# A change to a kernel

A Trainium2 kernel in raw Bass. Each change is traced through the code before it is run; then its result is given, and at the end why.

## The inputs

From the reference program:

~~~python
kernel_name = 'mk_adaln_d1_jaxref_r8_88c12a'
_drawn_inputs = setup_inputs
def setup_inputs(seed: int=0):
    np.random.seed(seed)
    _w = jnp.asarray
    def _L0_attn_setup():
        import math
        import jax, jax.numpy as jnp
        import numpy as np
        B, T, D = (2, 256, 256)
        NH, NKV = (32, 8)
        HD = D // NH
        key = jax.random.key(seed)
        kx, kq, kk, kv, ko = jax.random.split(key, 5)
        s = 1.0 / math.sqrt(D)
        return {'x': jax.random.normal(kx, (B, T, D), dtype=jnp.float32), 'wq': jax.random.normal(kq, (D, NH * HD), dtype=jnp.float32) * s, 'wk': jax.random.normal(kk, (D, NKV * HD), dtype=jnp.float32) * s, 'wv': jax.random.normal(kv, (D, NKV * HD), dtype=jnp.float32) * s, 'wo': jax.random.normal(ko, (NH * HD, D), dtype=jnp.float32) * s}
    _L0_attn_in = _L0_attn_setup()
    def _L0_ffn_setup():
        import jax, jax.numpy as jnp
        import numpy as np
        TOP_K = 4
        key = jax.random.key(seed)
        ks = jax.random.split(key, 8)
        B, S, D, E, H, HS = (2, 256, 256, 16, 128, 512)
        scaled = lambda k, shape, fan: jax.random.normal(k, shape, jnp.float32) * fan ** (-0.5)
        return {'x': jax.random.normal(ks[0], (B, S, D), jnp.float32), 'w_router': scaled(ks[1], (D, E), D), 'we1': scaled(ks[2], (E, D, H), D), 'we3': scaled(ks[3], (E, D, H), D), 'we2': scaled(ks[4], (E, H, D), H), 'ws1': scaled(ks[5], (D, HS), D), 'ws3': scaled(ks[6], (D, HS), D), 'ws2': scaled(ks[7], (HS, D), HS)}
    _L0_ffn_in = _L0_ffn_setup()
    _L0_c = _w((lambda *s: np.random.randn(*s).astype(np.float32) * 0.05)(2, 256))
    _L0_wmod = _w((lambda *s: np.random.randn(*s).astype(np.float32) * 0.05)(256, 6 * 256) * 256 ** (-0.5))
    _d = {'L0_attn_x': _L0_attn_in['x'], 'L0_attn_wq': _L0_attn_in['wq'], 'L0_attn_wk': _L0_attn_in['wk'], 'L0_attn_wv': _L0_attn_in['wv'], 'L0_attn_wo': _L0_attn_in['wo'], 'L0_ffn_w_router': _L0_ffn_in['w_router'], 'L0_ffn_we1': _L0_ffn_in['we1'], 'L0_ffn_we3': _L0_ffn_in['we3'], 'L0_ffn_we2': _L0_ffn_in['we2'], 'L0_ffn_ws1': _L0_ffn_in['ws1'], 'L0_ffn_ws3': _L0_ffn_in['ws3'], 'L0_ffn_ws2': _L0_ffn_in['ws2'], 'L0_c': _L0_c, 'L0_wmod': _L0_wmod}
    _x0 = _d['L0_attn_x']
    _d['L0_attn_x'] = jax.random.normal(jax.random.fold_in(jax.random.key(seed), 1), (2, 1024, 256), dtype=_x0.dtype)
    del _x0
    return _d
def setup_inputs(seed=0):
    import zlib
    import numpy as np
    out = dict(_drawn_inputs(seed))
    spreads = {}
    factors = {}
    for name, (base, spread) in spreads.items():
        noise = np.random.default_rng([zlib.crc32(name.encode()), seed]).standard_normal(out[name].shape)
        drawn = base * np.exp(spread * noise) if base else spread * noise
        out[name] = jnp.asarray(drawn.astype(out[name].dtype))
    for name, factor in factors.items():
        out[name] = (out[name] * factor).astype(out[name].dtype)
    return out
~~~

## The kernel

This version passes the check below. Parts that the changes do not touch are left out, as marked.

~~~python
from contextlib import ExitStack
import concourse.bass as bass
from concourse import mybir
F32 = mybir.dt.float32
F32R = mybir.dt.float32r
BF16 = mybir.dt.bfloat16
U32 = mybir.dt.uint32
ALU = mybir.AluOpType
ACT = mybir.ActivationFunctionType
AX = mybir.AxisListType
P = 128
B, T, D = 2, 1024, 256
NH, NKV, HD = 32, 8, 8
REP = NH // NKV
DC = D // P
TT = 512
TJ = TT // P
NT = B * T // P
GROUPS = B * NKV
TC = T // P
E, H, HS, TOPK = 16, 128, 512, 4
NE = E + HS // H
NEARLY = 8
NLATE = NE - NEARLY
WCOLS = DC * 2 * H + D
W13 = DC * 2 * H
EPS = 1e-5
# ... lines 28 to 37 left out
        n, key, part = i + 1, 0, 0
# ... lines 39 to 47 left out
UNITS = max_units()
# ... lines 49 to 55 left out
class Chain:
    def __init__(self, eng, sem, start):
        self.eng, self.sem, self.count, self.start = eng, sem, 0, start
    def link(self, ins):
        self.count += 1
        ins.then_inc(self.sem, 1)
        self.eng.wait_ge(self.sem, self.start + self.count)
def block_kernel(nc, x_in, wq_in, wk_in, wv_in, wo_in, wr_in, we1_in, we3_in, we2_in,
                 ws1_in, ws3_in, ws2_in, c_in, wmod_in, out):
    q_dram = nc.dram_tensor("q_parts", (2, GROUPS * REP * HD, T), F32, kind="Internal").ap()
    k_dram = nc.dram_tensor("k_parts", (2, GROUPS * HD, T), F32, kind="Internal").ap()
    y_dram = nc.dram_tensor("y_sums", (GROUPS, P, T), F32, kind="Internal").ap()
    r_dram = nc.dram_tensor("row_reciprocals", (B, NH, T), F32, kind="Internal").ap()
    x_view = x_in.rearrange("b (n p) d -> p (b n) d", p=P)
    out_view = out.rearrange("b (n p) d -> p (b n) d", p=P)
    whole = ExitStack()
    with whole:
        def sb(stack, name, shape, dt):
            return stack.enter_context(nc.sbuf_tensor(name, shape, dt))
        def sem(name):
            return whole.enter_context(nc.semaphore(name))
        psum = whole.enter_context(nc.psum_tensor("psum", [P, 8, 512], F32))
        bank = [psum[:, i, :] for i in range(8)]
        x_sb = sb(whole, "x_sb", [P, NT, D], F32)
        w_hi = sb(whole, "w_hi", [P, NEARLY, WCOLS], F32R)
        w_lo = sb(whole, "w_lo", [P, NEARLY, WCOLS], F32R)
        gate = sb(whole, "gate", [P, 2, B, D], F32)
        modc = sb(whole, "modc", [P, B, 2, DC, 2], F32)
        ident = sb(whole, "ident", [P, P], F32)
# ... lines 85 to 114 stand in the diff
        ka, kb = [[sb(attn, f"{n}{k}", [P, T], F32R) for k in range(2)] for n in ("ka", "kb")]
        v_all = sb(attn, "v_all", [P, GROUPS, TC, HD], F32)
        pro = ExitStack()
        wq_sb = sb(pro, "wq_sb", [P, DC, NH * HD], F32)
        wk_sb = sb(pro, "wk_sb", [P, DC, NKV * HD], F32)
        wv_sb = sb(pro, "wv_sb", [P, DC, NKV * HD], F32)
        wmod_sb = sb(pro, "wmod_sb", [P, DC, 6 * D], F32)
        c_sb = sb(pro, "c_sb", [P, DC, B], F32)
# ... lines 123 to 133 stand in the diff
        var1, sqrt1, xn1 = sem("var1_ready"), sem("sqrt1_done"), sem("xn1_ready")
# ... lines 135 to 144 stand in the diff
                sp.dma_start(c_sb[:, :, 0], c_in[0, :].rearrange("(c p) -> p c", p=P),
                             allow_slow_non_contiguous=True).then_inc(c_in_s, 16)
# ... lines 147 to 204 stand in the diff
                pe.wait_ge(wmod_s, 16)
# ... lines 206 to 215 stand in the diff
                        for kc in range(DC):
                            last = pe.matmul(bank[6 + g][:, b * D:(b + 1) * D], c_rep[:, kc, b, :],
# ... lines 218 to 300 stand in the diff
        v_aug = sb(core, "v_aug", [P, 2, TC, 32], F32)
        y_sb = sb(core, "y_sb", [P, 2, TT], F32)
        max_parts = sb(core, "max_parts", [P, REP, TC, PARTS], F32)
        neg_max = sb(core, "neg_max", [P, 2, REP * TC], F32)
        neg_max_f = sb(core, "neg_max_f", [P, REP * TC], F32)
        neg_max_t = sb(core, "neg_max_t", [2 * REP * TC, P], F32)
        w_raw = sb(core, "w_raw", [P, 2, WCOLS], F32)
        causal = sb(core, "causal", [P, P], BF16)
        ident4 = sb(core, "ident4", [P, REP, P], BF16)
        unit_bank, sum_bank = (4, 5, 6), 7
        qa_in, qb_in, raw_in = [[sem(f"{n}_{k}") for k in range(2)] for n in ("qa_loaded", "qb_loaded", "raw_loaded")]
        row_in, y_out = [[sem(f"{n}_{k}") for k in range(2)] for n in ("max_rows_loaded", "sums_out")]
        consts2, v_aug_s, parts_set = sem("consts2_ready"), sem("v_aug_ready"), sem("max_parts_set")
        unit_full, unit_free = sem("unit_full"), sem("unit_free")
        negm_done, negt_full, negt_done = sem("neg_max_done"), sem("neg_max_t_full"), sem("neg_max_t_done")
        st_full, p_full, p_masked, pv_done = sem("scores_full"), sem("probs_full"), sem("probs_masked"), sem("pv_done")
        y_done, hi2, lo2, d2 = sem("sums_copied"), sem("w_high_done"), sem("w_low_done"), sem("dve_chain2")
# ... lines 318 to 330 left out
        def load_expert(eng, raw, w1, w3, w2, loaded):
            cols = raw[:, 0:W13].rearrange("p (c w h) -> p c w h", c=DC, w=2)
# ... lines 333 to 352 left out
        with nc.Block() as block:
# ... lines 354 to 530 left out
            def _(dve):
                def unit(it, par, u):
# ... lines 533 to 535 left out
                    dve.tensor_reduce(out=max_parts[:, h0:h0 + nh, i, part],
                                      in_=bank[unit_bank[u % NB]][:, 0:nh * w].rearrange("p (k w) -> p k w", k=nh),
                                      axis=AX.X, op=ALU.max).then_inc(unit_free, 1)
                    if u == NU - 1:
                        dve.wait_ge(unit_free, NU * (group + 1))
                        wait_if(dve, negm_done, group)
                        chain = Chain(dve, d2, 2 * group)
                        chain.link(dve.tensor_reduce(out=neg_max_f[:], in_=max_parts[:].rearrange("p h i a -> p (h i) a"),
                                                     axis=AX.X, op=ALU.max, negate=True))
                        wait_if(dve, negt_full, group)
                        chain.link(dve.tensor_copy(neg_max[:, 0, :].bitcast(F32R), neg_max_f[:]))
                        dve.tensor_tensor(out=neg_max[:, 1, :].bitcast(F32R), in0=neg_max_f[:], in1=neg_max[:, 0, :],
                                          op=ALU.subtract).then_inc(negm_done, 1)
                def period(it, par, last=0, weights=True):
                    for s in range(NSTEP):
                        for at in ahead(it, par, s, last):
                            unit(*at)
                dve.memset(max_parts[:], LEAST).then_inc(parts_set, 1)
                for par in range(2):
                    dve.memset(kb[par][PROD:STACK, :].bitcast(F32), 1.0).then_inc(parts_set, 1)
                dve.wait_ge(parts_set, 3)
                for u in range(NU):
                    unit(0, 0, u)
                for u in range(AHEAD):
                    unit(0, 1, u)
                periods(dve, period)
        core.close()
        attn.close()
        moe = ExitStack()
        h2_hi = sb(moe, "h2_hi", [P, DC, B * T], F32R)
        h2_lo = sb(moe, "h2_lo", [P, DC, B * T], F32R)
        CWR = 3 * E
        cw_t = sb(moe, "cw_t", [CWR, B * T], BF16)
# ... lines 569 to 618 stand in the diff
                          allow_small_or_imprecise_dtypes=True).then_inc(consts3, 1)
                pool.memset(sel[:], 0.0).then_inc(consts3, 1)
                pool.wait_ge(consts3, 2)
                for part in range(3):
# ... lines 623 to 736 stand in the diff
        wl_raw = sb(moe, "wl_raw", [P, WCOLS], F32)
        mid = sb(moe, "mid", [P, 2, TT], F32)
        g_hi = sb(moe, "g_hi", [P, 2, TT], F32R)
        g_lo = sb(moe, "g_lo", [P, 2, TT], F32R)
        wl_in, wl_hi_s, wl_lo_s = sem("late_w_loaded"), sem("late_w_high"), sem("late_w_low")
        up_full, silu_done, mult_done, cw_full, cw_used = sem("up_full"), sem("silu_done"), sem("mult_done"), sem("cw_full"), sem("cw_used")
        ghi_done, glo_done, down_done = sem("g_high_done"), sem("g_low_done"), sem("down_done")
        y_read, fin_done, o_out, d4 = sem("y_read"), sem("out_ready"), sem("out_written"), sem("dve_chain4")
        def weights(e):
            return (w_hi[:, e, :], w_lo[:, e, :]) if e < NEARLY else (wl_hi[:, e - NEARLY, :], wl_lo[:, e - NEARLY, :])
        with nc.Block() as block:
            @block.sync
            def _(sp):
                for k in range(NLATE):
                    e = NEARLY + k
                    if k:
                        sp.wait_ge(wl_lo_s, k)
                    if e < E:
                        load_expert(sp, wl_raw[:], we1_in[e], we3_in[e], we2_in[e], wl_in)
                    else:
                        cols = slice((e - E) * H, (e - E + 1) * H)
                        load_expert(sp, wl_raw[:], ws1_in[:, cols], ws3_in[:, cols], ws2_in[cols, :], wl_in)
                with sp.Fori(0, B * T // TT) as t:
                    sp.wait_ge(fin_done, t + 2)
                    sp.dma_start(out_view[:, bass.ds(t * TJ, TJ), :], x_sb[:, bass.ds(t * TJ, TJ), :]).then_inc(o_out, 16)
# ... lines 762 to 880 left out
~~~

## The check

Each version is built for the chip and then run in the instruction-level simulator with its race detector on. The run must end, and the outputs must be finite and agree with the reference within bounds. A version can fail by a data race, a semaphore race, a deadlock, NaN or inf, wrong values, a read of memory that it has not written, or a refusal by the build. The simulator fills memory that was never written with NaN and refuses most reads of bytes that still belong to an earlier tile.

## Change 1, to the kernel above

~~~diff
--- before.py
+++ after.py
@@ -85,30 +85,30 @@
         ident_b = sb(whole, "ident_b", [P, P], BF16)
         wo_sb = sb(whole, "wo_sb", [P, DC, D], F32)
         wr_sb = sb(whole, "wr_sb", [P, DC, E], F32)
-        stats = sb(whole, "stats", [P, TJ, 6], F32)
-        mv = sb(whole, "mv", [P, TJ, 2], F32)
-        sd = sb(whole, "sd", [P, TJ], F32)
-        rstd = sb(whole, "rstd", [P, TJ], F32)
+        stats = sb(whole, "stats", [P, NT, 6], F32)
+        mv = sb(whole, "mv", [P, NT, 2], F32)
+        sd = sb(whole, "sd", [P, NT], F32)
+        rstd = sb(whole, "rstd", [P, NT], F32)
         def settled(eng):
             eng.sem_inc(passed, 1)
         passed = sem("passed")
-        def layer_norm(dve, link, sqrt_ready, sqrt_done, count, tile, xn):
+        def moments(dve, link, tile):
             settled(dve)
             for j in range(TJ):
-                ins = dve.bn_stats(stats[:, j, :], x_sb[:, tile + j, :])
-                if j == TJ - 1:
-                    link(ins)
+                ins = dve.bn_stats(stats[:, tile + j, :], x_sb[:, tile + j, :])
+            link(ins)
             settled(dve)
             for j in range(TJ):
-                ins = dve.bn_aggr(mv[:, j, :], stats[:, j, :])
-                if j == TJ - 1:
-                    link(ins)
+                ins = dve.bn_aggr(mv[:, tile + j, :], stats[:, tile + j, :])
+            link(ins)
+        def deviations(dve, link, sqrt_ready, sqrt_done):
             dve.tensor_scalar(sd[:, :], mv[:, :, 1], EPS, None, ALU.add).then_inc(sqrt_ready, 1)
-            dve.wait_ge(sqrt_done, count)
+            dve.wait_ge(sqrt_done, 1)
             link(dve.reciprocal(rstd[:, :], sd[:, :]))
+        def normalise(dve, tile, xn):
             for j in range(TJ):
-                ins = dve.tensor_scalar(xn[:, j, :], x_sb[:, tile + j, :], mv[:, j, 0:1],
-                                        rstd[:, j:j + 1], ALU.subtract, ALU.mult)
+                ins = dve.tensor_scalar(xn[:, j, :], x_sb[:, tile + j, :], mv[:, tile + j, 0:1],
+                                        rstd[:, bass.ds(tile + j, 1)], ALU.subtract, ALU.mult)
             return ins
         attn = ExitStack()
         qa, qb = [[sb(attn, f"{n}{k}", [P, REP, T], F32R) for k in range(2)] for n in ("qa", "qb")]
@@ -123,11 +123,13 @@
         c_rep = sb(pro, "c_rep", [P, DC, B, P], F32)
         g_sign = sb(pro, "g_sign", [P, 2, B, D], F32)
         g_size = sb(pro, "g_size", [P, 2, B, D], F32)
-        xn = sb(pro, "xn", [P, TJ, D], F32)
-        h_t = sb(pro, "h_t", [P, DC, TT], F32)
-        q_parts = sb(pro, "q_parts_sb", [P, 2, DC, TT], F32)
-        k_parts = sb(pro, "k_parts_sb", [NKV * HD, 2, TT], F32)
-        c_in_s, wmod_s, x_s, wqkv_s = sem("c_loaded"), sem("wmod_loaded"), sem("x_loaded"), sem("wqkv_loaded")
+        xn = sb(pro, "xn", [P, 2, TJ, D], F32)
+        h_t = sb(pro, "h_t", [P, 2, DC, TT], F32)
+        w_hi_flat, w_lo_flat = [w[:].rearrange("p e n -> p (e n)") for w in (w_hi, w_lo)]
+        q_parts = w_hi_flat[:, 0:4 * DC * TT].rearrange("p (k a m t) -> p k a m t", k=2, a=2, m=DC)
+        k_parts = w_lo_flat[0:NKV * HD, 0:4 * TT].rearrange("p (k a t) -> p k a t", k=2, a=2)
+        c_in_s, wmod_s, wqkv_s = sem("c_loaded"), sem("wmod_loaded"), sem("wqkv_loaded")
+        x_s = [sem(f"x_loaded_{k}") for k in range(2)]
         consts_s, c_silu, c_repd = sem("consts_ready"), sem("c_silu"), sem("c_repeated")
         modc_mm, gate_mm, mod_done = sem("modc_mm"), sem("gate_mm"), sem("mod_done")
         d1 = sem("dve_chain1")
@@ -135,10 +137,11 @@
         xt_full, ht_ready = sem("xt_full"), sem("ht_ready")
         q_full, k_full, v_full = sem("q_full"), sem("k_full"), sem("v_full")
         hi_done, lo_done, v_done = sem("qk_high_done"), sem("qk_low_done"), sem("v_done")
-        q_out, k_out = sem("q_out"), sem("k_out")
+        qk_out = [sem(f"qk_out_{k}") for k in range(2)]
+        OUTS1 = 16 * (2 * DC + 2)
         zeros_s = sem("stacks_zeroed")
-        NLINK1 = 3
         MODCOLS = [1, 0, 4, 3]
+        QKV = DC + 1
         with nc.Block() as block:
             @block.sync
             def _(sp):
@@ -147,58 +150,55 @@
                 sp.dma_start(c_sb[:, :, 1], c_in[1, :].rearrange("(c p) -> p c", p=P),
                              allow_slow_non_contiguous=True).then_inc(c_in_s, 16)
                 for q in range(4):
-                    sp.dma_start(x_sb[:, q * TJ:(q + 1) * TJ, :], x_view[:, q * TJ:(q + 1) * TJ, :]).then_inc(x_s, 16)
+                    sp.dma_start(x_sb[:, q * TJ:(q + 1) * TJ, :], x_view[:, q * TJ:(q + 1) * TJ, :]).then_inc(x_s[q % 2], 16)
                 sp.dma_start(wq_sb[:], wq_in.rearrange("(c p) n -> p c n", p=P)).then_inc(wqkv_s, 16)
                 sp.dma_start(wk_sb[:], wk_in.rearrange("(c p) n -> p c n", p=P)).then_inc(wqkv_s, 16)
                 sp.dma_start(wv_sb[:], wv_in.rearrange("(c p) n -> p c n", p=P)).then_inc(wqkv_s, 16)
                 sp.dma_start(wo_sb[:], wo_in.rearrange("(c p) n -> p c n", p=P)).then_inc(wqkv_s, 16)
                 sp.dma_start(wr_sb[:], wr_in.rearrange("(c p) n -> p c n", p=P)).then_inc(wqkv_s, 16)
-                sp.sem_inc(q_out, 16)
-                sp.sem_inc(k_out, 16)
                 with sp.Fori(0, B) as b:
                     for half in range(2):
                         n = 2 * b + half + 1
                         toks = slice(half * TT, (half + 1) * TT)
-                        sp.wait_ge(lo_done, 3 * n + 1)
                         for m in range(DC):
+                            sp.wait_ge(lo_done, QKV * n + m + 1)
                             for part in range(2):
                                 sp.dma_start(q_dram[part, bass.ds(b * NH * HD + m * P, P), toks],
-                                             q_parts[:, part, m, :]).then_inc(q_out, 16)
+                                             q_parts[:, half, part, m, :].bitcast(F32)).then_inc(qk_out[half], 16)
+                        sp.wait_ge(lo_done, QKV * n + QKV)
                         for part in range(2):
                             sp.dma_start(k_dram[part, bass.ds(b * NKV * HD, NKV * HD), toks],
-                                         k_parts[:, part, :]).then_inc(k_out, 16)
-                sp.wait_ge(q_out, 16 + 16 * 16)
-                sp.wait_ge(k_out, 16 + 16 * 8)
+                                         k_parts[:, half, part, :].bitcast(F32)).then_inc(qk_out[half], 16)
+                for half in range(2):
+                    sp.wait_ge(qk_out[half], 16 + OUTS1 * B)
             @block.gpsimd
             def _(pool):
                 pool.dma_start(wmod_sb[:], wmod_in.rearrange("(c p) n -> p c n", p=P)).then_inc(wmod_s, 16)
                 pool.memset(ident[:], 0.0).then_inc(consts_s, 1)
                 pool.memset(ident_b[:], 0.0).then_inc(consts_s, 1)
-                for tile in ka + kb + qa + qb:
-                    pool.memset(tile[:].bitcast(F32), 0.0).then_inc(zeros_s, 1)
                 pool.wait_ge(consts_s, 2)
                 for m in (ident, ident_b):
                     pool.affine_select(out=m[:, :], in_=m[:, :], compare_op=ALU.not_equal, fill=1.0, base=0,
                                        pattern=[[-1, P]], channel_multiplier=1).then_inc(consts_s, 1)
+                for tile in ka + kb + qa + qb:
+                    pool.memset(tile[:].bitcast(F32), 0.0).then_inc(zeros_s, 1)
             @block.scalar
             def _(act):
+                for half in range(2):
+                    act.sem_inc(qk_out[half], 16)
                 act.wait_ge(c_in_s, 32)
                 act.activation(c_sb[:], c_sb[:], ACT.Silu).then_inc(c_silu, 1)
+                act.wait_ge(var1, 1)
+                act.activation(sd[:], sd[:], ACT.Sqrt).then_inc(sqrt1, 1)
                 with act.Fori(0, B) as b:
                     for half in range(2):
                         n = 2 * b + half + 1
-                        act.wait_ge(var1, n)
-                        act.activation(sd[:], sd[:], ACT.Sqrt).then_inc(sqrt1, 1)
+                        act.wait_ge(qk_out[half], OUTS1 * b + 16)
                         for m in range(DC):
-                            act.wait_ge(q_full, 2 * (n - 1) + m + 1)
-                            if m == 0:
-                                act.wait_ge(q_out, 64 * (n - 1) + 16)
-                            act.activation(q_parts[:, 0, m, :].bitcast(F32R), bank[2 + m][:], ACT.Copy)\
-                               .then_inc(hi_done, 1)
+                            act.wait_ge(q_full, DC * (n - 1) + m + 1)
+                            act.activation(q_parts[:, half, 0, m, :], bank[2 + m][:], ACT.Copy).then_inc(hi_done, 1)
                         act.wait_ge(k_full, n)
-                        act.wait_ge(k_out, 32 * (n - 1) + 16)
-                        act.activation(k_parts[:, 0, :].bitcast(F32R), bank[4][0:NKV * HD, :], ACT.Copy)\
-                           .then_inc(hi_done, 1)
+                        act.activation(k_parts[:, half, 0, :], bank[4][0:NKV * HD, :], ACT.Copy).then_inc(hi_done, 1)
             @block.tensor
             def _(pe):
                 pe.wait_ge(c_silu, 1)
@@ -206,10 +206,42 @@
                 for k, which in enumerate(MODCOLS):
                     for c in range(DC):
                         for kc in range(DC):
-                            last = pe.matmul(bank[0][:, (k * DC + c) * B:(k * DC + c + 1) * B],
+                            last = pe.matmul(bank[5][:, (k * DC + c) * B:(k * DC + c + 1) * B],
                                              wmod_sb[:, kc, which * D + c * P:which * D + (c + 1) * P],
                                              c_sb[:, kc, :], start=(kc == 0), stop=(kc == DC - 1))
                 last.then_inc(modc_mm, 1)
+                pe.wait_ge(consts_s, 4)
+                pe.wait_ge(wqkv_s, 16 * 5)
+                with pe.Fori(0, B) as b:
+                    for half in range(2):
+                        n = 2 * b + half + 1
+                        pe.wait_ge(xn1, n)
+                        for c in range(DC):
+                            for j in range(TJ):
+                                last = pe.transpose(bank[6 * half + c][:, j * P:(j + 1) * P],
+                                                    xn[:, half, j, c * P:(c + 1) * P], ident[:])
+                            last.then_inc(xt_full, 1)
+                    for half in range(2):
+                        n = 2 * b + half + 1
+                        pe.wait_ge(ht_ready, DC * n)
+                        for m in range(DC):
+                            pe.wait_ge(lo_done, QKV * (n - 1) + m + 1)
+                            for kc in range(DC):
+                                last = pe.matmul(bank[2 + m][:], wq_sb[:, kc, m * P:(m + 1) * P], h_t[:, half, kc, :],
+                                                 start=(kc == 0), stop=(kc == DC - 1))
+                            last.then_inc(q_full, 1)
+                        pe.wait_ge(lo_done, QKV * (n - 1) + QKV)
+                        for kc in range(DC):
+                            last = pe.matmul(bank[4][0:NKV * HD, :], wk_sb[:, kc, :], h_t[:, half, kc, :],
+                                             start=(kc == 0), stop=(kc == DC - 1))
+                        last.then_inc(k_full, 1)
+                        pe.wait_ge(v_done, n)
+                        for j in range(TJ):
+                            for kc in range(DC):
+                                last = pe.matmul(bank[5][:, j * NKV * HD:(j + 1) * NKV * HD],
+                                                 h_t[:, half, kc, j * P:(j + 1) * P], wv_sb[:, kc, :],
+                                                 start=(kc == 0), stop=(kc == DC - 1))
+                        last.then_inc(v_full, 1)
                 pe.wait_ge(c_repd, 1)
                 for g, which in enumerate((2, 5)):
                     for b in range(B):
@@ -218,83 +250,57 @@
                                              wmod_sb[:, kc, which * D:(which + 1) * D],
                                              start=(kc == 0), stop=(kc == DC - 1))
                 last.then_inc(gate_mm, 1)
-                pe.wait_ge(wqkv_s, 16 * 5)
-                pe.wait_ge(consts_s, 4)
-                pe.wait_ge(mod_done, 1)
-                with pe.Fori(0, B) as b:
-                    for half in range(2):
-                        n = 2 * b + half + 1
-                        pe.wait_ge(xn1, n)
-                        for c in range(DC):
-                            for j in range(TJ):
-                                last = pe.transpose(bank[c][:, j * P:(j + 1) * P], xn[:, j, c * P:(c + 1) * P],
-                                                    ident[:])
-                            last.then_inc(xt_full, 1)
-                        pe.wait_ge(ht_ready, 2 * n)
-                        pe.wait_ge(lo_done, 3 * (n - 1) + 1)
-                        for m in range(DC):
-                            for kc in range(DC):
-                                last = pe.matmul(bank[2 + m][:], wq_sb[:, kc, m * P:(m + 1) * P], h_t[:, kc, :],
-                                                 start=(kc == 0), stop=(kc == DC - 1))
-                            last.then_inc(q_full, 1)
-                        for kc in range(DC):
-                            last = pe.matmul(bank[4][0:NKV * HD, :], wk_sb[:, kc, :], h_t[:, kc, :],
-                                             start=(kc == 0), stop=(kc == DC - 1))
-                        last.then_inc(k_full, 1)
-                        pe.wait_ge(v_done, n)
-                        for j in range(TJ):
-                            for kc in range(DC):
-                                last = pe.matmul(bank[5][:, j * NKV * HD:(j + 1) * NKV * HD],
-                                                 h_t[:, kc, j * P:(j + 1) * P], wv_sb[:, kc, :],
-                                                 start=(kc == 0), stop=(kc == DC - 1))
-                        last.then_inc(v_full, 1)
             @block.vector
             def _(dve):
                 dve.sem_inc(v_done, 1)
-                dve.sem_inc(lo_done, 1)
+                dve.sem_inc(lo_done, QKV)
+                chain = Chain(dve, d1, 0)
+                for q in range(2 * B):
+                    dve.wait_ge(x_s[q % 2], 16 * (q // 2 + 1))
+                    moments(dve, chain.link, q * TJ)
                 dve.wait_ge(c_silu, 1)
                 dve.tensor_copy(c_rep[:], c_sb[:].unsqueeze(3).to_broadcast([P, DC, B, P])).then_inc(c_repd, 1)
-                setup = Chain(dve, d1, 0)
+                deviations(dve, chain.link, var1, sqrt1)
                 dve.wait_ge(modc_mm, 1)
                 for norm in range(2):
-                    cols = bank[0][:, 8 * norm:8 * norm + 8].rearrange("p (k c b) -> p b c k", k=2, c=DC)
+                    cols = bank[5][:, 8 * norm:8 * norm + 8].rearrange("p (k c b) -> p b c k", k=2, c=DC)
                     ins = dve.tensor_copy(modc[:, :, norm, :, :], cols)
-                setup.link(ins)
+                chain.link(ins)
                 dve.tensor_scalar(modc[:, :, :, :, 0], modc[:, :, :, :, 0], 1.0, None, ALU.add).then_inc(mod_done, 1)
-                dve.wait_ge(gate_mm, 1)
-                rows = psum[:, 6:8, :].rearrange("p g (b d) -> p g b d", b=B)
-                dve.tensor_scalar(g_sign[:], rows, 0.0, 2.0, ALU.is_ge, ALU.mult)
-                setup.link(dve.tensor_scalar(g_size[:], rows, -1.0, 0.25, ALU.mult, ALU.max))
-                setup.link(dve.tensor_tensor(out=g_size[:], in0=g_size[:], in1=rows, op=ALU.max))
-                for g in range(2):
-                    ins = dve.scalar_tensor_tensor(out=gate[:, g, :, :], in0=g_sign[:, g, :, :], scalar=-1.0,
-                                                   in1=g_size[:, g, :, :], op0=ALU.add, op1=ALU.mult)
-                setup.link(ins)
-                setup.link(dve.tensor_scalar(gate[:, 1, :, :], gate[:, 1, :, :], 1.0 / (TOPK + 1), None, ALU.mult))
                 dve.wait_ge(mod_done, 1)
-                dve.wait_ge(x_s, 64)
                 with dve.Fori(0, B) as b:
                     for half in range(2):
+                        normalise(dve, b * TC + half * TJ, xn[:, half]).then_inc(xn1, 1)
+                    for half in range(2):
                         n = 2 * b + half + 1
-                        chain = Chain(dve, d1, NLINK1 * (n - 1) + setup.count)
-                        layer_norm(dve, chain.link, var1, sqrt1, n, b * TC + half * TJ, xn).then_inc(xn1, 1)
-                        assert chain.count == NLINK1
                         for c in range(DC):
-                            dve.wait_ge(xt_full, 2 * (n - 1) + c + 1)
-                            dve.tensor_scalar(h_t[:, c, :], bank[c][:], modc[:, b, 0, c, 0:1],
+                            dve.wait_ge(xt_full, DC * (n - 1) + c + 1)
+                            dve.tensor_scalar(h_t[:, half, c, :], bank[6 * half + c][:], modc[:, b, 0, c, 0:1],
                                               modc[:, b, 0, c, 1:2], ALU.mult, ALU.add).then_inc(ht_ready, 1)
+                    for half in range(2):
+                        n = 2 * b + half + 1
                         for m in range(DC):
-                            dve.wait_ge(hi_done, 3 * (n - 1) + m + 1)
-                            dve.tensor_tensor(out=q_parts[:, 1, m, :].bitcast(F32R), in0=bank[2 + m][:],
-                                              in1=q_parts[:, 0, m, :], op=ALU.subtract).then_inc(lo_done, 1)
-                        dve.wait_ge(hi_done, 3 * n)
-                        dve.tensor_tensor(out=k_parts[:, 1, :].bitcast(F32R), in0=bank[4][0:NKV * HD, :],
-                                          in1=k_parts[:, 0, :], op=ALU.subtract).then_inc(lo_done, 1)
+                            dve.wait_ge(hi_done, QKV * (n - 1) + m + 1)
+                            dve.tensor_tensor(out=q_parts[:, half, 1, m, :], in0=bank[2 + m][:],
+                                              in1=q_parts[:, half, 0, m, :].bitcast(F32), op=ALU.subtract).then_inc(lo_done, 1)
+                        dve.wait_ge(hi_done, QKV * n)
+                        dve.tensor_tensor(out=k_parts[:, half, 1, :], in0=bank[4][0:NKV * HD, :],
+                                          in1=k_parts[:, half, 0, :].bitcast(F32), op=ALU.subtract).then_inc(lo_done, 1)
                         dve.wait_ge(v_full, n)
                         dve.tensor_copy(v_all[:, bass.ds(b * NKV, NKV), half * TJ:(half + 1) * TJ, :]
                                         .rearrange("p g j d -> p j g d"),
                                         bank[5][:, 0:TJ * NKV * HD].rearrange("p (j g d) -> p j g d", j=TJ, g=NKV))\
                            .then_inc(v_done, 1)
+                dve.wait_ge(gate_mm, 1)
+                rows = psum[:, 6:8, :].rearrange("p g (b d) -> p g b d", b=B)
+                dve.tensor_scalar(g_sign[:], rows, 0.0, 2.0, ALU.is_ge, ALU.mult)
+                chain.link(dve.tensor_scalar(g_size[:], rows, -1.0, 0.25, ALU.mult, ALU.max))
+                chain.link(dve.tensor_tensor(out=g_size[:], in0=g_size[:], in1=rows, op=ALU.max))
+                for g in range(2):
+                    ins = dve.scalar_tensor_tensor(out=gate[:, g, :, :], in0=g_sign[:, g, :, :], scalar=-1.0,
+                                                   in1=g_size[:, g, :, :], op0=ALU.add, op1=ALU.mult)
+                chain.link(ins)
+                dve.tensor_scalar(gate[:, 1, :, :], gate[:, 1, :, :], 1.0 / (TOPK + 1), None, ALU.mult)
         pro.close()
         core = ExitStack()
         probs = sb(core, "probs", [P, LAG + 1, REP, TT], F32)
@@ -569,50 +575,51 @@
         sel = sb(moe, "sel", [CWR, E, P], BF16)
         post = ExitStack()
         l_sb = sb(post, "l_sb", [P, B, T // 4], F32)
-        r_sb = sb(post, "r_sb", [P, B, T // 4], F32)
-        y_t = sb(post, "y_t", [P, DC, TT], F32)
-        r_t = sb(post, "r_t", [P, DC, TT], F32)
-        yn = sb(post, "yn", [P, DC, TT], F32)
+        y_t = sb(post, "y_t", [P, 2, DC, TT], F32)
+        r_t = sb(post, "r_t", [P, 2, DC, TT], F32)
         att = sb(post, "att", [P, TJ, D], F32)
-        xn2 = sb(post, "xn2", [P, TJ, D], F32)
-        h2 = sb(post, "h2", [P, DC, TT], F32)
+        xn2 = sb(post, "xn2", [P, 2, TJ, D], F32)
+        h2 = sb(post, "h2", [P, 2, DC, TT], F32)
         iota16 = sb(post, "iota16", [P, E], F32)
-        lg = sb(post, "lg", [P, TJ, E], F32)
-        lmax = sb(post, "lmax", [P, TJ], F32)
-        top = sb(post, "top", [P, TJ, 8], F32)
-        top_i = sb(post, "top_i", [P, TJ, 8], U32)
-        top_f = sb(post, "top_f", [P, TJ, 8], F32)
-        hit = sb(post, "hit", [P, TJ, TOPK, E], F32)
-        cw = sb(post, "cw", [P, TJ, E], F32)
-        cw_rest = sb(post, "cw_rest", [P, TJ, E], F32)
-        wsum = sb(post, "wsum", [P, TJ], F32)
-        cw_parts = sb(post, "cw_parts", [P, TJ, 3, E], BF16)
-        l_in, l_recip, r_out, y_in, yn_done = sem("l_loaded"), sem("l_reciprocal"), sem("r_out"), sem("y_loaded"), sem("yn_done")
-        att_full, att_read, var2, sqrt2, xn2_done = sem("att_full"), sem("att_read"), sem("var2_ready"), sem("sqrt2_done"), sem("xn2_done")
+        lg = sb(post, "lg", [P, NT, E], F32)
+        lmax = sb(post, "lmax", [P, NT], F32)
+        top = sb(post, "top", [P, NT, 8], F32)
+        top_i = sb(post, "top_i", [P, NT, 8], U32)
+        top_f = sb(post, "top_f", [P, NT, 8], F32)
+        hit = sb(post, "hit", [P, NT, TOPK, E], F32)
+        cw = sb(post, "cw", [P, NT, E], F32)
+        cw_rest = sb(post, "cw_rest", [P, NT, E], F32)
+        wsum = sb(post, "wsum", [P, NT], F32)
+        cw_parts = sb(post, "cw_parts", [P, NT, 3, E], BF16)
+        l_recip, r_out = sem("l_reciprocal"), sem("r_out")
+        l_in = [sem(f"l_loaded_{b}") for b in range(B)]
+        y_in = [sem(f"y_loaded_{k}") for k in range(2)]
+        yn_done, att_full, att_done = sem("yn_done"), sem("att_full"), sem("att_gated")
+        var2, sqrt2, xn2_done = sem("var2_ready"), sem("sqrt2_done"), sem("xn2_done")
         xt2_full, h2_done, h2_hi_s, h2_lo_s = sem("xt2_full"), sem("h2_done"), sem("h2_high_done"), sem("h2_low_done")
         lg_full, lg_ready, lg_exp, cwp_done = sem("logits_full"), sem("logits_ready"), sem("logits_exp"), sem("cw_parts_done")
-        cwt_full, cwt_done, consts3, d3 = sem("cw_t_full"), sem("cw_t_done"), sem("consts3_ready"), sem("dve_chain3")
-        NLINK3 = 19
+        cwt_full, consts3, d3 = sem("cw_t_full"), sem("consts3_ready"), sem("dve_chain3")
+        NLINK3 = 3
+        lg_bank, cwt_bank = 4, (5, 6)
         with nc.Block() as block:
             @block.sync
             def _(sp):
                 for b in range(B):
                     rows = y_dram[b * NKV:(b + 1) * NKV].rearrange("g (h r) (q t) -> g h r q t", r=32, q=4)
-                    sp.dma_start(l_sb[:, b, :], rows[:, :, HD, :, :]).then_inc(l_in, 16)
-                sp.wait_ge(l_recip, 1)
+                    sp.dma_start(l_sb[:, b, :], rows[:, :, HD, :, :]).then_inc(l_in[b], 16)
                 for b in range(B):
-                    sp.dma_start(r_dram[b].rearrange("n (q t) -> (n q) t", q=4), r_sb[:, b, :]).then_inc(r_out, 16)
-                sp.wait_ge(r_out, 32)
+                    sp.wait_ge(l_recip, b + 1)
+                    sp.dma_start(r_dram[b].rearrange("n (q t) -> (n q) t", q=4), l_sb[:, b, :]).then_inc(r_out, 16)
+                sp.wait_ge(r_out, 16 * B)
                 with sp.Fori(0, B) as b:
                     for half in range(2):
-                        n = 2 * b + half + 1
                         toks = slice(half * TT, (half + 1) * TT)
-                        sp.wait_ge(yn_done, n)
+                        sp.wait_ge(att_full, 2 * b + half + 1)
                         for m in range(DC):
+                            src = r_dram[b, 16 * m:16 * m + 16, toks].unsqueeze(1).to_broadcast([16, HD, TT])
+                            sp.dma_start(r_t[:, half, m, :], src).then_inc(y_in[half], 16)
                             src = y_dram[bass.ds(b * NKV + 4 * m, 4), :, toks].rearrange("g (h r) t -> g h r t", r=32)
-                            sp.dma_start(y_t[:, m, :], src[:, :, 0:HD, :]).then_inc(y_in, 16)
-                            src = r_dram[b, 16 * m:16 * m + 16, toks].unsqueeze(1).to_broadcast([16, HD, TT])
-                            sp.dma_start(r_t[:, m, :], src).then_inc(y_in, 16)
+                            sp.dma_start(y_t[:, half, m, :], src[:, :, 0:HD, :]).then_inc(y_in[half], 16)
             @block.gpsimd
             def _(pool):
                 pool.iota(iota16[:], pattern=[[1, E]], base=0, channel_multiplier=0,
@@ -623,114 +630,136 @@
                     pool.affine_select(out=sel[:], in_=sel[:], compare_op=ALU.not_equal, fill=1.0, base=-part * E,
                                        pattern=[[-1, E], [0, P]], channel_multiplier=1).then_inc(consts3, 1)
                     pool.wait_ge(consts3, 3 + part)
+                with pool.Fori(0, B) as b:
+                    for half in range(2):
+                        pool.wait_ge(y_in[half], 64 * (b + 1))
+                        pool.tensor_tensor(out=y_t[:, half], in0=y_t[:, half], in1=r_t[:, half], op=ALU.mult)\
+                            .then_inc(yn_done, 1)
+                with pool.Fori(0, B) as b:
+                    for half in range(2):
+                        toks = bass.ds(b * T + half * TT, TT)
+                        pool.wait_ge(h2_hi_s, DC * (2 * b + half + 1))
+                        pool.tensor_tensor(out=h2_lo[:, :, toks], in0=h2[:, half], in1=h2_hi[:, :, toks].bitcast(F32),
+                                           op=ALU.subtract).then_inc(h2_lo_s, 1)
             @block.scalar
             def _(act):
+                act.wait_ge(var2, 1)
+                act.activation(sd[:], sd[:], ACT.Sqrt).then_inc(sqrt2, 1)
                 with act.Fori(0, B) as b:
                     for half in range(2):
                         n = 2 * b + half + 1
-                        act.wait_ge(var2, n)
-                        act.activation(sd[:], sd[:], ACT.Sqrt).then_inc(sqrt2, 1)
-                        at = b * T + half * TT
                         for c in range(DC):
-                            act.wait_ge(h2_done, 2 * (n - 1) + c + 1)
-                            act.activation(h2_hi[:, c, bass.ds(at, TT)], h2[:, c, :], ACT.Copy).then_inc(h2_hi_s, 1)
-                        act.wait_ge(lg_ready, n)
-                        act.activation(lg[:], lg[:], ACT.Exp).then_inc(lg_exp, 1)
-                        act.wait_ge(cwt_full, n)
-                        act.activation(cw_t[:, bass.ds(at, TT)], bank[5].bitcast(BF16)[0:CWR, 0:TT], ACT.Copy).then_inc(cwt_done, 1)
+                            act.wait_ge(h2_done, DC * (n - 1) + c + 1)
+                            act.activation(h2_hi[:, c, bass.ds(b * T + half * TT, TT)], h2[:, half, c, :], ACT.Copy)\
+                               .then_inc(h2_hi_s, 1)
+                act.wait_ge(lg_ready, 1)
+                act.activation(lg[:], lg[:], ACT.Exp).then_inc(lg_exp, 1)
+                for b in range(B):
+                    act.wait_ge(cwt_full, b + 1)
+                    act.activation(cw_t[:, b * T:(b + 1) * T], bank[cwt_bank[b]].bitcast(BF16)[0:CWR, 0:T], ACT.Copy)
             @block.tensor
             def _(pe):
+                pe.sem_inc(att_full, 2)
+                pe.sem_inc(lg_full, 2)
                 with pe.Fori(0, B) as b:
                     for half in range(2):
                         n = 2 * b + half + 1
-                        pe.wait_ge(yn_done, n + 1)
+                        pe.wait_ge(yn_done, n)
+                        pe.wait_ge(att_done, n)
                         for j in range(TJ):
                             for m in range(DC):
-                                last = pe.matmul(bank[j // 2][:, (j % 2) * D:(j % 2 + 1) * D], yn[:, m, j * P:(j + 1) * P],
+                                last = pe.matmul(bank[2 * half + j // 2][:, (j % 2) * D:(j % 2 + 1) * D],
+                                                 y_t[:, half, m, j * P:(j + 1) * P],
                                                  wo_sb[:, m, :], start=(m == 0), stop=(m == DC - 1))
                         last.then_inc(att_full, 1)
-                        pe.wait_ge(xn2_done, n)
+                with pe.Fori(0, B) as b:
+                    for half in range(2):
+                        pe.wait_ge(xn2_done, 2 * b + half + 1)
                         for c in range(DC):
                             for j in range(TJ):
-                                last = pe.transpose(bank[2 + c][:, j * P:(j + 1) * P], xn2[:, j, c * P:(c + 1) * P], ident[:])
+                                last = pe.transpose(bank[2 * half + c][:, j * P:(j + 1) * P],
+                                                    xn2[:, half, j, c * P:(c + 1) * P], ident[:])
                             last.then_inc(xt2_full, 1)
-                        pe.wait_ge(h2_done, 2 * n)
+                    for half in range(2):
+                        pe.wait_ge(h2_done, DC * (2 * b + half + 1))
                         for j in range(TJ):
                             for c in range(DC):
-                                last = pe.matmul(bank[4][:, j * E:(j + 1) * E], h2[:, c, j * P:(j + 1) * P], wr_sb[:, c, :],
+                                last = pe.matmul(bank[lg_bank][:, bass.ds((b * TC + half * TJ + j) * E, E)],
+                                                 h2[:, half, c, j * P:(j + 1) * P], wr_sb[:, c, :],
                                                  start=(c == 0), stop=(c == DC - 1))
                         last.then_inc(lg_full, 1)
-                        pe.wait_ge(cwp_done, n)
-                        pe.wait_ge(cwt_done, n)
-                        settled(pe)
-                        for j in range(TJ):
-                            last = pe.transpose(bank[5].bitcast(BF16)[0:CWR, j * P:(j + 1) * P],
-                                                cw_parts[:, j].rearrange("p a e -> p (a e)"), ident_b[:])
-                        last.then_inc(cwt_full, 1)
+                pe.wait_ge(cwp_done, 1)
+                for b in range(B):
+                    for j in range(TC):
+                        last = pe.transpose(bank[cwt_bank[b]].bitcast(BF16)[0:CWR, j * P:(j + 1) * P],
+                                            cw_parts[:, b * TC + j].rearrange("p a e -> p (a e)"), ident_b[:])
+                    last.then_inc(cwt_full, 1)
             @block.vector
             def _(dve):
-                dve.sem_inc(yn_done, 1)
-                dve.sem_inc(cwt_done, 1)
-                dve.wait_ge(l_in, 32)
-                dve.reciprocal(r_sb[:], l_sb[:]).then_inc(l_recip, 1)
-                dve.wait_ge(consts3, 1)
+                dve.sem_inc(att_done, 2)
+                dve.sem_inc(h2_lo_s, 2)
+                for b in range(B):
+                    dve.wait_ge(l_in[b], 16)
+                    dve.reciprocal(l_sb[:, b, :], l_sb[:, b, :]).then_inc(l_recip, 1)
                 with dve.Fori(0, B) as b:
                     for half in range(2):
                         n = 2 * b + half + 1
                         tile = b * TC + half * TJ
                         chain = Chain(dve, d3, NLINK3 * (n - 1))
-                        link = chain.link
-                        dve.wait_ge(y_in, 64 * n)
-                        dve.tensor_tensor(out=yn[:], in0=y_t[:], in1=r_t[:], op=ALU.mult).then_inc(yn_done, 1)
-                        dve.wait_ge(att_full, n)
-                        link(dve.tensor_tensor(out=att[:], in0=psum[:, 0:2, :].rearrange("p a (c d) -> p (a c) d", c=2),
-                                               in1=gate[:, 0, bass.ds(b, 1), :].to_broadcast([P, TJ, D]), op=ALU.mult))
-                        link(dve.tensor_tensor(out=x_sb[:, bass.ds(tile, TJ), :], in0=x_sb[:, bass.ds(tile, TJ), :],
-                                               in1=att[:], op=ALU.add))
-                        layer_norm(dve, link, var2, sqrt2, n, tile, xn2).then_inc(xn2_done, 1)
+                        dve.wait_ge(att_full, n + 2)
+                        dve.tensor_tensor(out=att[:], in0=psum[:, 2 * half:2 * half + 2, :].rearrange("p a (c d) -> p (a c) d", c=2),
+                                          in1=gate[:, 0, bass.ds(b, 1), :].to_broadcast([P, TJ, D]), op=ALU.mult)\
+                           .then_inc(att_done, 1)
+                        dve.wait_ge(att_done, n + 2)
+                        chain.link(dve.tensor_tensor(out=x_sb[:, bass.ds(tile, TJ), :], in0=x_sb[:, bass.ds(tile, TJ), :],
+                                                     in1=att[:], op=ALU.add))
+                        moments(dve, chain.link, tile)
+                        assert chain.count == NLINK3
+                chain = Chain(dve, d3, NLINK3 * 2 * B)
+                link = chain.link
+                deviations(dve, link, var2, sqrt2)
+                with dve.Fori(0, B) as b:
+                    for half in range(2):
+                        normalise(dve, b * TC + half * TJ, xn2[:, half]).then_inc(xn2_done, 1)
+                    for half in range(2):
+                        n = 2 * b + half + 1
+                        dve.wait_ge(h2_lo_s, n)
+                        dve.wait_ge(lg_full, n)
                         for c in range(DC):
-                            dve.wait_ge(xt2_full, 2 * (n - 1) + c + 1)
-                            dve.tensor_scalar(h2[:, c, :], bank[2 + c][:], modc[:, b, 1, c, 0:1],
+                            dve.wait_ge(xt2_full, DC * (n - 1) + c + 1)
+                            dve.tensor_scalar(h2[:, half, c, :], bank[2 * half + c][:], modc[:, b, 1, c, 0:1],
                                               modc[:, b, 1, c, 1:2], ALU.mult, ALU.add).then_inc(h2_done, 1)
-                        for c in range(DC):
-                            dve.wait_ge(h2_hi_s, 2 * (n - 1) + c + 1)
-                            at = b * T + half * TT
-                            dve.tensor_tensor(out=h2_lo[:, c, bass.ds(at, TT)], in0=h2[:, c, :],
-                                              in1=h2_hi[:, c, bass.ds(at, TT)].bitcast(F32), op=ALU.subtract).then_inc(h2_lo_s, 1)
-                        dve.wait_ge(lg_full, n)
-                        logits = bank[4][:, 0:TJ * E].rearrange("p (j e) -> p j e", j=TJ)
-                        link(dve.tensor_reduce(out=lmax[:], in_=logits, axis=AX.X, op=ALU.max))
-                        dve.tensor_tensor(out=lg[:], in0=logits, in1=lmax[:].unsqueeze(2).to_broadcast([P, TJ, E]),
-                                          op=ALU.subtract).then_inc(lg_ready, 1)
-                        dve.wait_ge(lg_exp, n)
-                        settled(dve)
-                        for j in range(TJ):
-                            ins = dve.max(top[:, j, :], lg[:, j, :])
-                        link(ins)
-                        settled(dve)
-                        for j in range(TJ):
-                            ins = dve.max_index(top_i[:, j, :], top[:, j, :], lg[:, j, :])
-                        link(ins)
-                        link(dve.tensor_copy(top_f[:], top_i[:]))
-                        for j in range(TJ):
-                            ins = dve.tensor_tensor(out=hit[:, j], in0=iota16[:].unsqueeze(1).to_broadcast([P, TOPK, E]),
-                                                    in1=top_f[:, j, 0:TOPK].unsqueeze(2).to_broadcast([P, TOPK, E]),
-                                                    op=ALU.is_equal)
-                        link(ins)
-                        link(dve.tensor_reduce(out=cw[:], in_=hit[:].rearrange("p j r e -> p j e r"), axis=AX.X, op=ALU.add))
-                        link(dve.tensor_tensor(out=cw[:], in0=cw[:], in1=lg[:], op=ALU.mult))
-                        link(dve.tensor_reduce(out=wsum[:], in_=cw[:], axis=AX.X, op=ALU.add))
-                        link(dve.reciprocal(wsum[:], wsum[:]))
-                        link(dve.tensor_scalar(wsum[:], wsum[:], float(TOPK), None, ALU.mult))
-                        link(dve.tensor_tensor(out=cw[:], in0=cw[:], in1=wsum[:].unsqueeze(2).to_broadcast([P, TJ, E]),
-                                               op=ALU.mult))
-                        link(dve.tensor_copy(cw_parts[:, :, 0, :], cw[:]))
-                        link(dve.tensor_tensor(out=cw_rest[:], in0=cw[:], in1=cw_parts[:, :, 0, :], op=ALU.subtract))
-                        link(dve.tensor_copy(cw_parts[:, :, 1, :], cw_rest[:]))
-                        dve.tensor_tensor(out=cw_parts[:, :, 2, :], in0=cw_rest[:], in1=cw_parts[:, :, 1, :],
-                                          op=ALU.subtract).then_inc(cwp_done, 1)
-                        dve.wait_ge(cwt_full, n)
-                        assert chain.count == NLINK3, chain.count
+                dve.wait_ge(lg_full, 2 * B + 2)
+                logits = bank[lg_bank][:, 0:NT * E].rearrange("p (j e) -> p j e", j=NT)
+                link(dve.tensor_reduce(out=lmax[:], in_=logits, axis=AX.X, op=ALU.max))
+                dve.tensor_tensor(out=lg[:], in0=logits, in1=lmax[:].unsqueeze(2).to_broadcast([P, NT, E]),
+                                  op=ALU.subtract).then_inc(lg_ready, 1)
+                dve.wait_ge(lg_exp, 1)
+                settled(dve)
+                for j in range(NT):
+                    ins = dve.max(top[:, j, :], lg[:, j, :])
+                link(ins)
+                settled(dve)
+                for j in range(NT):
+                    ins = dve.max_index(top_i[:, j, :], top[:, j, :], lg[:, j, :])
+                link(ins)
+                dve.wait_ge(consts3, 1)
+                link(dve.tensor_copy(top_f[:], top_i[:]))
+                for r in range(TOPK):
+                    ins = dve.tensor_tensor(out=hit[:, :, r, :], in0=iota16[:].unsqueeze(1).to_broadcast([P, NT, E]),
+                                            in1=top_f[:, :, r:r + 1].to_broadcast([P, NT, E]), op=ALU.is_equal)
+                link(ins)
+                link(dve.tensor_reduce(out=cw[:], in_=hit[:].rearrange("p j r e -> p j e r"), axis=AX.X, op=ALU.add))
+                link(dve.tensor_tensor(out=cw[:], in0=cw[:], in1=lg[:], op=ALU.mult))
+                link(dve.tensor_reduce(out=wsum[:], in_=cw[:], axis=AX.X, op=ALU.add))
+                link(dve.reciprocal(wsum[:], wsum[:]))
+                link(dve.tensor_scalar(wsum[:], wsum[:], float(TOPK), None, ALU.mult))
+                link(dve.tensor_tensor(out=cw[:], in0=cw[:], in1=wsum[:].unsqueeze(2).to_broadcast([P, NT, E]), op=ALU.mult))
+                link(dve.tensor_copy(cw_parts[:, :, 0, :], cw[:]))
+                link(dve.tensor_tensor(out=cw_rest[:], in0=cw[:], in1=cw_parts[:, :, 0, :], op=ALU.subtract))
+                link(dve.tensor_copy(cw_parts[:, :, 1, :], cw_rest[:]))
+                dve.tensor_tensor(out=cw_parts[:, :, 2, :], in0=cw_rest[:], in1=cw_parts[:, :, 1, :],
+                                  op=ALU.subtract).then_inc(cwp_done, 1)
         post.close()
         wl_hi = sb(moe, "wl_hi", [P, NLATE, WCOLS], F32R)
         wl_lo = sb(moe, "wl_lo", [P, NLATE, WCOLS], F32R)
~~~

### Trace

1. Hunks in order.
 - `stats`, `mv`, `sd`, `rstd` grow from TJ to NT. `layer_norm` splits into `moments`, `deviations` and `normalise`.
 - `xn` and `h_t` gain a half index. `q_parts` and `k_parts` become views of `w_hi` and `w_lo`. `x_s` becomes two semaphores, and `q_out`/`k_out` become `qk_out[2]`.
 - SP: x loads go to `x_s[q % 2]`, with per-m output waits.
 - Pool: the zeroing memsets move later. ACT: one Sqrt, and it seeds `qk_out`.
 - PE: modc goes to bank 5, transposes to banks 0, 1, 6, 7, and gate matmuls move to the end. DVE is reordered to match.
 - Post block: halves doubled, routing done once over NT tiles. The product and `h2_lo` go to Pool. Logits use bank 4, cw transposes banks 5 and 6. New `att_done`, `l_in[2]`, `y_in[2]`.

2. Space and views. `w_hi` holds 8 * 768 = 6144 words per partition. `q_parts` takes 4 * 2 * 512 = 4096 of them and `k_parts` 2048 on 64 partitions, so both fit. The prologue drops 12 KiB of `q_parts`/`k_parts` and adds 8 KiB for `xn` and `h_t`, so it shrinks. The printed weight use of `w_hi` starts in later blocks, and SP ends this one with `sp.wait_ge(qk_out[half], 16 + OUTS1 * B)`.

3. X loads. SP issues, with no wait between them: q=0 on `x_s[0]`, q=1 on `x_s[1]`, q=2 on `x_s[0]`, q=3 on `x_s[1]`. DVE runs `dve.wait_ge(x_s[q % 2], 16 * (q // 2 + 1))`, which gives x_s[0]>=16, x_s[1]>=16, x_s[0]>=32, x_s[1]>=32. Can the first wait be met by anything other than load 0? Each load adds 16 as single increments, one per participating DMA engine. Loads 0 and 2 are in flight together on one semaphore, whose total reaches 32. Ten increments of load 0 and six of load 2 satisfy 16.
 - The Trainium skill's DMA page states exactly this: two DMAs in flight sharing one semaphore let a wait pass before the earlier one has fully landed, and completion is not FIFO per issuing engine.
 - Does any line hold load 2 back until DVE has passed the first wait? The SP loop has none; the next SP wait is on `lo_done`, after all loads. The old code waited `x_s` for 64, the whole total, which had no such ambiguity. The split into two semaphores separates only neighbours, so q=0/q=2 and q=1/q=3 still share.
 - Consequence: `moments(dve, chain.link, 0)` may read `x_sb[:, 0:4]` before it has landed. This is a wait that different increments can meet.

4. `qk_out`. ACT adds 16 to each. Per half and b the DMAs are 4 for q and 2 for k, 96 = OUTS1. ACT waits 16 at b=0; no DMA can have counted, because SP needs `lo_done`, which needs ACT's `hi_done`. At b=1 it waits 112, the exact total of seed plus the b=0 set, and the b=1 set cannot start before ACT goes on. The final wait of 208 is the total. No ambiguity here.

5. `lo_done`. The seed is 3. PE at n=1 waits 1, 2, 3; at n=2 it waits 4, 5, 6, each after the matching subtraction of n=1; at n=4 it waits 10, 11, 12. SP at n=1 waits 4, 5, 6 and at n=4 13, 14, 15, with 3 + 12 = 15 available. `hi_done` at n=1 is 1, 2, 3 and follows ACT's order q0, q1, k.

6. Bank 5. The modc results are read by DVE before `mod_done`. PE's V matmul into bank 5 follows `pe.wait_ge(ht_ready, DC * n)`, and DVE raises `ht_ready` only after `dve.wait_ge(mod_done, 1)`. The removed PE wait on `mod_done` is therefore covered. V at n=2 waits `v_done` 2 (seed 1 plus the first copy).

7. Banks 0, 1, 6, 7, `xn` and `h_t`. The b=1 transposes come after PE has waited `ht_ready` 4, so DVE's reads are over. DVE rewrites `xn` for b=1 after having waited `xt_full` 4. It rewrites `h_t` after `v_full` 2. Gate matmuls into 6 and 7 follow `ht_ready` 8, and DVE reads them after `gate_mm`.

8. Statistics. `deviations` reads all of `mv` after the linked `bn_aggr`; Sqrt waits `var1`; DVE waits `sqrt1` and links the reciprocal. All 16 columns are written: q=0..3 covers tiles 0 to 15. In the post block the Fori covers tiles 0, 4, 8, 12, and NLINK3 = 3 matches one add plus two moment links.

9. Post loads. `l_in[b]` receives one DMA each, wait 16. `y_in[half]` takes four DMAs per b, 64. The b=1 set waits `att_full` 3 or 4 (seed 2), which needs PE to have used `yn_done`, which follows Pool's 64 wait. Pool reaches 128 only by the second set. `y_t` and `r_t` are free by the same chain. Here the two batches never overlap, unlike step 3.

10. Attention output. PE at n=3 needs `att_done` 3 = seed 2 plus DVE's first read of banks 0 and 1. DVE waits `att_full` n+2, from 3 to 6. The `att` buffer is rewritten only after the linked add.

11. h2. DVE at n=3 waits `h2_lo_s` 3 and `lg_full` 3, each seed 2 plus the first half. Pool waits `h2_hi_s` DC*n, so ACT has read `h2` too. Pool touches only SBUF operands. The b=1 transposes follow PE's `h2_done` 4 wait, which frees banks 0 to 3.

12. Routing. Bank 4 holds 16 * 16 = 256 fp32 columns, fully written at `lg_full` 6. Banks 5 and 6 each take 1024 bf16, 2048 bytes, exactly one bank, and each transpose writes 128 aligned elements. `cw_parts` is complete at `cwp_done`. No wait cycle appears: Pool's two loops, PE's two loops and DVE's two loops follow the same order.

13. Weighing. Bank reuse, seeds and totals hold throughout. What stays open is step 3: `x_s[0]` and `x_s[1]` each count two loads that are in flight together, and DVE waits for 16. It arises on the first wait for x, before any later section, and needs no unlucky address. The forecast is that the semaphore check reports it; the stale read of `x_sb` is the data side of the same fault. The residual doubt is whether the check models loads of one queue as finishing in order.

Verdict before the run: it fails with a semaphore race (chance of passing: 22 in 100).

### Result

The version failed with a semaphore race.

~~~text
SemaphoreRace: DVE (I-366) waits for semaphore $104 x_loaded_0 >= 16, which can be met by SP (I-54) (incremented it to 16) and also by SP (I-56) (incremented it to 32): on hardware the wait may pass after either.
~~~

## Trying a fix

Step 3 found this fault. `x_loaded_0` is `x_s[0]`: I-54 matches the load for q=0, I-56 the load for q=2, and DVE's I-366 its first wait for 16. Increments of either load can meet that wait, and `x_loaded_1` is shared alike by q=1 and q=3.

~~~diff
--- before.py
+++ after.py
@@ -130,5 +130,5 @@
         k_parts = w_lo_flat[0:NKV * HD, 0:4 * TT].rearrange("p (k a t) -> p k a t", k=2, a=2)
         c_in_s, wmod_s, wqkv_s = sem("c_loaded"), sem("wmod_loaded"), sem("wqkv_loaded")
-        x_s = [sem(f"x_loaded_{k}") for k in range(2)]
+        x_s = [sem(f"x_loaded_{k}") for k in range(2 * B)]
         consts_s, c_silu, c_repd = sem("consts_ready"), sem("c_silu"), sem("c_repeated")
         modc_mm, gate_mm, mod_done = sem("modc_mm"), sem("gate_mm"), sem("mod_done")
@@ -151,5 +151,5 @@
                              allow_slow_non_contiguous=True).then_inc(c_in_s, 16)
                 for q in range(4):
-                    sp.dma_start(x_sb[:, q * TJ:(q + 1) * TJ, :], x_view[:, q * TJ:(q + 1) * TJ, :]).then_inc(x_s[q % 2], 16)
+                    sp.dma_start(x_sb[:, q * TJ:(q + 1) * TJ, :], x_view[:, q * TJ:(q + 1) * TJ, :]).then_inc(x_s[q], 16)
                 sp.dma_start(wq_sb[:], wq_in.rearrange("(c p) n -> p c n", p=P)).then_inc(wqkv_s, 16)
                 sp.dma_start(wk_sb[:], wk_in.rearrange("(c p) n -> p c n", p=P)).then_inc(wqkv_s, 16)
@@ -257,5 +257,5 @@
                 chain = Chain(dve, d1, 0)
                 for q in range(2 * B):
-                    dve.wait_ge(x_s[q % 2], 16 * (q // 2 + 1))
+                    dve.wait_ge(x_s[q], 16)
                     moments(dve, chain.link, q * TJ)
                 dve.wait_ge(c_silu, 1)
~~~

Each of the four loads now owns a semaphore whose total is 16, so every DVE wait names exactly one load, and the loads can still overlap the statistics. Two more semaphores are needed, and the printed sections suggest room for them. The `qk_out`, `y_in` and `l_in` waits stand at totals or seeds. The main risk is a second fault that this early stop hid in the rearranged later sections. Chance of passing: 80 in 100.

The patched version passed the check.

The run confirms that one semaphore per load clears the message and that no second fault shows in the check; the patched version was not run on a chip. The patch cures the fault, gives up no overlap and costs two semaphores. Room for them rested partly on left-out lines. "stand at totals or seeds" is inexact: `y_in` is waited for at 64 of 128 and `qk_out` at 112 of 208, safe because the next set is held back.

## Why change 1 failed

The rule comes from the message: a wait that the increments of either of two DMAs can meet is refused. Load 2 is not counted by the wait for 16, and nothing orders it after that wait or after load 0. Before the change `dve.wait_ge(x_s, 64)` asked for the sum of all four loads.

A chip could be harmed. The Trainium skill's DMA page says that a DMA's engines finish independently and that two DMAs in flight on one semaphore let a wait pass before the earlier one has landed, with stale data observed on trn2. `bn_stats` could then read part of `x_sb` before it arrived; not run here.

The trace in hindsight. The forecast for change 1 was right, and step 3 decided it. The recounts hold: 96 and 208 for `qk_out`, 15 for `lo_done`, 256 columns in bank 4, 2048 bytes in banks 5 and 6. Step 2 speaks only of the printed weight use of `w_hi`; any use in left-out lines could not be traced. Step 13's doubt, whether loads of one queue are taken to finish in order, is settled: the checker does not assume it. The patched version passed, which agrees with step 13's reading that step 3 was the one point left open.

To carry over. When one wait for the total of several DMAs is split into earlier partial waits, check that every increment that a partial wait does not count is ordered after that wait or after the increments that it counts. Several DMAs may share a semaphore when the wait counts them all, as the sets on `y_in` and `qk_out` do; alternating two semaphores over four unthrottled loads still pairs q with q+2.
